# A change to a kernel

A Trainium2 kernel in raw Bass. Each change is traced through the code before it is run; then its result is given, and at the end why.

## The inputs

From the reference program:

~~~python
kernel_name = 'mk_adaln_ffn_d2_seqx_r4_87d449'
~~~

The reference program's inputs, by name, type and shape:

~~~text
x: float32 [64, 64, 1024]
cond_128: float32 [64, 128]
fside_S_0: float32 [64]
L0_cond_weight: float32 [64, 16, 9]
L0_cond_c_weight: float32 [64, 128]
L0_ffn_weight: float32 [1024, 1024]
L1_cond_W0: float32 [128, 128]
L1_cond_b0: float32 [128]
L1_cond_W1: float32 [128, 128]
L1_cond_b1: float32 [128]
L1_cond_W2: float32 [128, 8]
L1_cond_b2: float32 [8]
L1_cond_weight: float32 [8, 64, 64, 1]
L1_cond_bias_k: float32 [8, 64]
L1_ffn_W: float32 [1024, 1024]
L1_ffn_b: float32 [1024]
L1_ffn_A: float32 [1024, 32]
L1_ffn_Bmat: float32 [32, 1024]
L1_ffn_LiMEs: float32 [8, 32]
~~~

## The kernel

This version passes the check below. Parts that the changes do not touch are left out, as marked.

~~~python
from contextlib import ExitStack
import numpy as np
import concourse.bass as bass
from concourse import mybir
F32 = mybir.dt.float32
F16 = mybir.dt.float16
BF16 = mybir.dt.bfloat16
U32 = mybir.dt.uint32
I32 = mybir.dt.int32
ALU = mybir.AluOpType
ACT = mybir.ActivationFunctionType
AX = mybir.AxisListType
P = 128
B, CH, L = 64, 64, 1024
GRP, CG = 4, 16
TAPS = 9
PH = 8
MB = L // PH
MW = MB + 1
NT = B // 2
NL = L // P
HALF = L // 2
NK, HID = 8, 128
R, E = 32, 8
ZR = R + E
NTOK = B * CH
NANCH = NTOK // 2
NJ = NANCH // P
ZW = 64 + ZR
QMAX = 127.0
HALF_BIAS = 1536.0
MAGIC = 12582912.0 + 0x6600
# ... lines 33 to 40 left out
PACK = {}
PACK_W = 0
for _name, _n in (("condT", B), ("w_ctx", GRP * P), ("fside", GRP), ("mw0", HID), ("mw1", HID), ("mw2", NK), ("mb01", 2), ("mb2", NK),
                  ("w8", NL * E), ("a", NL * R), ("limes", R), ("mixb", CH), ("limes4", 4 * R)):
    PACK[_name] = slice(PACK_W, PACK_W + _n)
    PACK_W += _n
PACK_1 = PACK["w8"].start
def program(nc, x, x_phases, conv_taps, pack, w_nat, w_rows, w_q, mix_w, w_b, b_ffn, out):
    ctx = ExitStack()
    with ctx:
        ctx.enter_context(nc.allow_non_contiguous_dma(reason="small weights"))
        def sb(name, shape, dt):
            return ctx.enter_context(nc.sbuf_tensor(name, shape, dt))
        sems = {}
        def sem(name):
            if name not in sems:
                sems[name] = ctx.enter_context(nc.semaphore(name))
            return sems[name]
        def wait(eng, name, val):
            if val > 0:
                eng.wait_ge(sem(name), val)
        ffn_wT = sb("ffn_wT", [P, 2, NL, L], F16)
        wq_nat = ffn_wT[:, :, :, :].rearrange("p a c l -> p (a c l)").bitcast(F32)
# ... lines 64 to 70 stand in the diff
        mixT = sb("mixT", [P, NT, P], F32)
        mix_flat = mixT[:, :, :].rearrange("p a t -> p (a t)").bitcast(F16)
        zT = sb("zT", [P, NTOK], F32)
        agg = zT[:, 0:CH * 32].rearrange("b (i o) -> b i o", i=CH)
        x_in = sb("x_in", [P, 3, L], F32)
        x_ph = sb("x_ph", [P, 3, GRP * 2 * MW], F32)
        yb = sb("yb", [P, 2, 8, MB], F32)
        yv = sb("yv", [P, 8, MB], F32)
        yq_both = sb("yq_both", [P, 2, L], BF16)
        yq = yv[:, :, :].bitcast(F16).rearrange("p s (m w) -> p s m w", w=2)[:, :, :, 0]
        yqT = yq_both[:, :, :].rearrange("p a (s m) -> p a s m", s=PH)
        f_both = sb("f_both", [P, 2, L], F16)
        f16 = f_both[:, 0, :]
        abs_junk = f_both[:, 1, :].bitcast(BF16)
        x1 = sb("x1", [P, 2, L], F32)
        wst = sb("wst", [P, 2, L], F32)
        wsc_b = sb("wsc_b", [P, L], F32)
        bias_b = sb("bias_b", [P, L], F32)
        wsum_b = sb("wsum_b", [P, L], F32)
        row_bias = sb("row_bias", [P, L], F32)
        b_rank = row_bias[0:R, :]
        ident = sb("ident", [P, P], F32)
        identb = sb("identb", [P, P], BF16)
        identh = sb("identh", [P, P], F16)
        ones16 = sb("ones16", [P, 1], F16)
        ones_b = sb("ones_b", [P, P], BF16)
        conv_w = sb("conv_w", [P, GRP, 16 * CG], F32)
        pk = sb("pk", [P, PACK_W], F32)
        b_flat = sb("b_flat", [P, 256], F32)
        kw_flat = sb("kw_flat", [P, 256], F32)
        bias_flat = sb("bias_flat", [P, NL], F32)
        ybias = sb("ybias", [P, B, GRP], F32)
        agg_b = sb("agg_b", [B, CH], F32)
        mixb_row = sb("mixb_row", [NT, P], F32)
        row_ends = sb("row_ends", [NT, 3, P], F16)
        w_ends = sb("w_ends", [NL, 2, P], F16)
        b_ends = sb("b_ends", [P, 2, NL], F16)
        h0 = sb("h0", [HID, B], F32)
        h1 = sb("h1", [HID, B], F32)
# ... lines 110 to 117 stand in the diff
        wq_inv = sb("wq_inv", [P, NL], F32)
        z_w = sb("z_w", [P, NL, ZW], F16)
        z_col = sb("z_col", [P, 1], F32)
        scal = sb("scal", [P, 1], F32)
        s_max = sb("s_max", [P, 7], F32)
        s_top = sb("s_top", [7, 1], F32)
        s_exp = sb("s_exp", [P, 6], F32)
        s_up = sb("s_up", [P, 6], F32)
        s_down = sb("s_down", [P, 6], F32)
        w_part = sb("w_part", [P, NL], F32)
        w_sum = sb("w_sum", [P, NL], F32)
        w_max = sb("w_max", [P, 1], F32)
        w_top = sb("w_top", [1, 1], F32)
        w_exp = sb("w_exp", [P, 1], F32)
        w_up = sb("w_up", [P, 1], F32)
        w_down = sb("w_down", [P, 1], F32)
        rowmax = sb("rowmax", [P, 8], F32)
        chanmax = sb("chanmax", [8, CG], F32)
        chanmax_rep = sb("chanmax_rep", [8, PH, CG], F32)
        yscale = sb("yscale", [P, 8], F32)
        yinv = sb("yinv", [P, 8], F32)
        tok_junk = sb("tok_junk", [P, 8], F32)
# ... lines 140 to 148 left out
        b_parts = sb("b_parts", [3 * R + 5, L], F16)
# ... lines 150 to 157 left out
        pair_top = sb("pair_top", [P, PAIRS], F32)
        pair_inv = sb("pair_inv", [P, KEPT], F32)
        ratio = sb("ratio", [P, KEPT], F32)
        gsm = sb("gsm", [P, 6, NJ], F32)
        gmx = sb("gmx", [P, 8], F32)
        g_top = sb("g_top", [2, 1], F32)
        gate = yb[:, 0, :, :].rearrange("p n (j e) -> p n j e", e=E)
        top8 = yv[:, 0, :].rearrange("p (j e) -> p j e", e=E)
        gateT = wsc_b[:, 0:P]
        ps = ctx.enter_context(nc.psum_tensor("ps", [P, 8 * 512], F32))
        def bank(n, k=1):
            return ps[:, n * 512:(n + k) * 512]
        ps_conv, ps_mix, ps_tr, ps_small, ps_dense = bank(0, 2), bank(2, 2), bank(4), bank(5), bank(6, 2)
        ps_trh = ps_tr.bitcast(F16)
        ps_g = bank(2, 4)
        agg_dram = nc.dram_tensor("agg_scratch", [2, B, CH, 32], F32, kind="Internal").ap()
        ends_dram = nc.dram_tensor("ends_scratch", [3, NT, P], F16, kind="Internal").ap()
        rows_dram = nc.dram_tensor("rows_scratch", [4, L], F16, kind="Internal").ap()
        aggb_dram = nc.dram_tensor("aggb_scratch", [B * CH], F32, kind="Internal").ap()
        x1_dram = nc.dram_tensor("x1_scratch", [NT, P, L], F32, kind="Internal").ap()
        x2_dram = nc.dram_tensor("x2_scratch", [KEPT, P, L], F32, kind="Internal").ap()
        def acc_bank(t, h):
# ... lines 180 to 185 stand in the diff
            return bank(6 + h) if n % 2 == 0 else bank(h)
        def delta_bank(n, h):
            return bank(2 + 2 * (n % 2) + h)
        def pair_banks(j):
            return bank(6 + j % 2), bank(0), bank(7 - j % 2)
        def x2_slot(n):
            return (KEPT + n) % RING
        def xb(n):
            s = n % NXB
            if s == 0:
                return x_ph[:, 2, 0:L]
            if s < 4:
                return x_in[:, s - 1, :]
            return x1[:, s - 4, :] if s < 6 else wst[:, s - 6, :]
        stage_b = (row_bias[:, :], conv_w[:, :, :].rearrange("p g n -> p (g n)"))
        def t_stage(q, r):
            return wst[:, r, :] if q % 2 == 0 else stage_b[r]
        t_homes = (x_ph[:, :, :].rearrange("p s n -> p (s n)")[:, 0:2 * L].bitcast(F16), wqT_flat[:, NTOK:2 * NTOK],
                   mix_flat[:, 0:4 * L], mix_flat[:, 4 * L:8 * L])
        def t_home(q):
            return t_homes[q].rearrange("p (w r n) -> p w r n", w=2, r=2)
        def x_sum(i):
            return (bias_b, wsum_b)[i]
        s_homes = ((yq_both[:, :, :].rearrange("p a n -> p (a n)").bitcast(F16), f_both[:, :, :].rearrange("p a n -> p (a n)")),
                   (stage_b[1].bitcast(F16), wsc_b[:, :].bitcast(F16)))
        def s_home(j, i):
            return s_homes[j % 2][i].rearrange("p (s a n) -> p s a n", s=2, a=2)
        x_t = x.rearrange("(t b) c l -> t (b c) l", b=2)
        out_t = out.rearrange("(t b) c l -> t (b c) l", b=2)
        block = ctx.enter_context(nc.Block())
        @block.sync
        def _(sp):
            def load_wq(o):
                sp.dma_start(wq_nat[:, o * L:(o + 1) * L], w_q[o * P:(o + 1) * P, :]).then_inc(sem(f"wq_loaded{o}"), 16)
            def load_phases(t):
                wait(sp, "conv_ready", t - 2)
                sp.dma_start(x_ph[:, t % 3, :], x_phases[t]).then_inc(sem(f"ph_loaded{t % 3}"), 16)
            def load_x(t):
                wait(sp, "x1_ready", 2 * (t - 2))
                sp.dma_start(x_in[:, t % 3, :], x_t[t]).then_inc(sem(f"x_loaded{t % 3}"), 16)
            load_wq(0)
            sp.dma_start(pk[:, 0:PACK_1], pack[:, 0:PACK_1]).then_inc(sem("pack1_loaded"), 16)
            load_wq(1)
# ... lines 229 to 237 stand in the diff
            load_phases(1)
            load_wq(5)
            sp.dma_start(b_flat[:, :], w_b.rearrange("r (a l) -> (r a) l", a=4)).then_inc(sem("flat_loaded"), 16)
            sp.dma_start(kw_flat[:, :], mix_w.rearrange("k o i a -> (k o i a)").rearrange("(p n) -> p n", p=P)).then_inc(sem("flat_loaded"), 16)
            sp.dma_start(bias_flat[:, :], b_ffn.rearrange("(p n) -> p n", n=NL)).then_inc(sem("flat_loaded"), 16)
            load_wq(6)
            load_wq(7)
            load_x(0)
            load_phases(2)
            load_x(1)
            sp.dma_start(b_rank, w_b).then_inc(sem("b_loaded"), 16)
            load_phases(3)
            load_x(2)
            sp.wait_ge(sem("agg_ready"), 4)
            for h in range(2):
                sp.dma_start(agg_dram[h], agg[h * B:(h + 1) * B]).then_inc(sem("scratch_saved"), 16)
            sp.wait_ge(sem("scratch_saved"), 32)
            sp.wait_ge(sem("mixT_zeroed"), 2)
            for h in range(2):
                for e in range(2):
                    sp.dma_start(mixT[e * CH:(e + 1) * CH, :, e * CH + 32 * h:e * CH + 32 * h + 32],
                                 agg_dram[h].rearrange("(t e) i o -> e i t o", e=2)[e]).then_inc(sem("mixT_loaded"), 16)
            sp.wait_ge(sem("agg_b_ready"), 1)
            sp.dma_start(aggb_dram.rearrange("(b o) -> b o", o=CH), agg_b[:, :]).then_inc(sem("scratch_saved"), 16)
            sp.wait_ge(sem("scratch_saved"), 48)
            sp.dma_start(zT[64:ZW, :], aggb_dram.rearrange("(a n) -> a n", a=1).to_broadcast([ZR, NTOK])).then_inc(sem("agg_b_loaded"), 16)
# ... lines 264 to 318 left out
            for c in range(1, NT + 3):
# ... lines 320 to 333 left out
                if c == 2:
                    sp.dma_start(bias_b[:, :], b_ffn.rearrange("(a l) -> a l", a=1).to_broadcast([P, L])).then_inc(sem("bias_loaded"), 16)
# ... lines 336 to 352 left out
            fetch_x2(7)
            fetch_x1(6)
            fetch_x1(7)
            fetch_x2(8)
            fetch_x2(9)
            sp.wait_ge(sem("row_ends_ready"), 3)
            for i in range(3):
                sp.dma_start(ends_dram[i], row_ends[:, i, :]).then_inc(sem("scratch_saved"), 16)
            sp.wait_ge(sem("scratch_saved"), 128)
            for row, i in ((0, 0), (1, 0), (2, 1), (3, 2), (4, 2)):
                sp.dma_start(z_parts[3 * R + row:3 * R + row + 1, :], ends_dram[i:i + 1].rearrange("a t p -> a (t p)")).then_inc(sem("z_rows_loaded"), 16)
            for n in range(8, NT, 2):
                if n + 2 < NT:
                    fetch_x2(n + 2)
                    fetch_x2(n + 3)
                fetch_x1(n)
                fetch_x1(n + 1)
        @block.tensor
        def _(pe):
            mm, tr = nc.tensor.matmul, nc.tensor.transpose
            def wq_transposed(o):
                pe.wait_ge(sem("wq_rounded"), o + 1)
# ... lines 375 to 380 stand in the diff
                last.then_inc(sem("wqT_psum"), 1)
            def wq_scales_out(h):
                pe.wait_ge(sem("wq_rounded"), 4 * h + 4)
                pe.wait_ge(sem("agg_ready"), 4)
                if h == 0:
                    pe.wait_ge(sem("agg_b_ready"), 1)
# ... lines 387 to 402 stand in the diff
                wait(pe, f"ph_loaded{t % 3}", 16 * (t // 3 + 1))
                wait(pe, "yb_ready", t)
                xp = x_ph[:, t % 3, :].rearrange("p (g b m) -> p g b m", g=GRP, b=2)
                lo, hi = slice(0, P // 2), slice(P // 2, P)
                here, there = slice(0, MB), slice(1, MW)
                def part(g, o, k, w, view, first=False, last=False):
                    return mm(ps_conv[o, g * 2 * MB:(g + 1) * 2 * MB], conv_w[k, g, w.start + o.start:w.start + o.stop], xp[k, g, :, view],
                              start=first, stop=last, skip_group_check=True)
                for g in range(GRP):
                    if g == 2 and t > 3:
                        wait(pe, "f_ready", 2 * t - 4)
                    part(g, lo, slice(0, P), slice(P, 2 * P), here, first=g % 2 == 0)
                    part(g, hi, slice(0, P), slice(0, P), there, first=g % 2 == 0)
                for g in range(2):
                    part(g, lo, hi, slice(0, P), there, last=g == 1)
                    part(g + 2, lo, lo, slice(0, P), there, last=g == 1)
                    part(g, hi, lo, slice(P, 2 * P), here, last=g == 1)
                    last = part(g + 2, hi, hi, slice(P, 2 * P), here, last=g == 1)
                last.then_inc(sem("conv_ready"), 1)
            def z_done(c):
                return max(2 * (c // 2) - 4, 0)
            def row_total(t):
# ... lines 425 to 428 left out
                mm(ps_small[:, 140:141], ones_b[:, :], top, start=True, stop=True).then_inc(sem("total_psum"), 1)
            def tokens_out(t):
                wait(pe, "yv_ready", t + 1)
                wait(pe, "yqT_ready", t)
                if t == 0:
                    pe.wait_ge(sem("agg_ready"), 4)
                for s in range(8):
                    last = tr(ps_trh[:, s * P:(s + 1) * P], yq[:, s, :], identh[:, :])
                last.then_inc(sem("yqT_psum"), 1)
            def mix(t):
# ... lines 439 to 442 left out
                for k in range(NL):
                    for j in range(2):
                        for e in range(2):
                            b, l = slice(e * CH, (e + 1) * CH), k * P + j * 64
                            last = mm(bank(2 + e)[j * 64:(j + 1) * 64, k * CH:(k + 1) * CH], x1[b, t % 2, l:l + 64], mixT[b, t, b],
                                      start=True, stop=True)
                last.then_inc(sem("mix_ready"), 2)
            def int_product(t, h, lo=0, hi=PH):
                if lo == 0:
                    wait(pe, "yqT_ready", t + 1)
                    wait(pe, "f_ready", 2 * t - 1 + h)
                    if t == 0:
                        pe.wait_ge(sem("wqT_ready"), 4 * h + 4)
# ... lines 456 to 460 left out
                for p in range(lo, hi):
                    last = mm(acc_bank(t, h), yqT[:, t % 2, p, :], wqT[:, p, h * HALF:(h + 1) * HALF], start=p == 0, stop=p == PH - 1)
                if hi == PH:
                    last.then_inc(sem("acc_ready"), 1)
            def max_rows(t):
                wait(pe, "rowmax_ready", t + 1)
                wait(pe, "bound_ready", 2 * (t - 3) + 1)
                tr(ps_small[0:8, 0:P], rowmax[:, :], ident[:, :]).then_inc(sem("rowmaxT_ready"), 1)
            def max_back(t):
                wait(pe, "chanmax_ready", t + 1)
                tr(ps_small[:, 128:136], chanmax_rep[:, :, :].rearrange("p a c -> p (a c)"), ident[0:8, 0:8]).then_inc(sem("max_psum"), 1)
            def z_bias_sums():
                pe.wait_ge(sem("z_w_ready"), 1)
                for n, c in ((0, 0), (1, 64)):
                    for k in range(NL):
                        last = mm(bank(7)[64:ZW, 0:1], z_w[:, k, c:c + ZR], ones16[:, 0:1],
                                  start=n == 0 and k == 0, stop=n == 1 and k == NL - 1)
                last.then_inc(sem("z_col_psum"), 1)
            def rank_pair(t):
# ... lines 480 to 487 left out
                for k in range(NL):
                    mm(rank[0:ZW, 0:2 * P], z_w[:, k, :], x2_cols[:, s:s + 2, 0, k, :], start=k == 0, stop=False, skip_group_check=True)
                for k in range(NL):
                    o = 64 * (k % 2)
                    last = mm(rank[o:o + ZR, 0:2 * P], z_w[:, k, 0:ZR], x2_cols[:, s:s + 2, 1, k, :],
                              start=False, stop=k >= NL - 2, skip_group_check=True)
                last.then_inc(sem("z_psum"), 1)
            anchors = zT.rearrange("p (j a e) -> p j a e", a=P, e=2)
            def logits_out(j):
                wait(pe, "z_ready", 2 * j + 2)
                if j == 0:
                    pe.wait_ge(sem("gate_w_ready"), 1)
                    pe.wait_ge(sem("limesT_ready"), 1)
                o = 256 + j * 2 * E
                return mm(ps_small[:, o:o + 2 * E], anchors[0:ZR, j, :, 1], gate_w[:, :], start=True, stop=True)
            def dense(n, h, lo=0, hi=NL):
# ... lines 504 to 513 left out
                    wait(pe, "folded", 2 * n - 3 + h)
                o = dense_bank(n, h)
                for k in range(lo, hi):
                    for i, (a, w) in enumerate(((0, 0), (0, 1), (1, 0))):
                        last = mm(o, x2_cols[:, x2_slot(n), a, k, :], ffn_wT[:, w, k, h * HALF:(h + 1) * HALF],
                                  start=k == 0 and i == 0, stop=k == NL - 1 and i == 2)
                if hi == NL:
                    last.then_inc(sem("dense_ready"), 1)
            def warm(n):
                for _ in range(n):
                    mm(bank(3)[:, 0:P], identb[:, :], identb[:, :], start=True, stop=True)
            pe.wait_ge(sem("ident_ready"), 2)
            warm(24)
            pe.wait_ge(sem("pack1_loaded"), 16)
            for g in range(GRP):
                last = mm(ps_small[:, 128 + g * B:128 + (g + 1) * B], pk[:, PACK["w_ctx"]][:, g * P:(g + 1) * P],
                          pk[:, PACK["condT"]], start=True, stop=True)
            last.then_inc(sem("ctx_psum"), 1)
            mm(bank(2)[:, 0:B], pk[:, PACK["mw0"]], pk[:, PACK["condT"]], start=True, stop=True).then_inc(sem("mlp_psum"), 1)
            warm(4)
            pe.wait_ge(sem("h_act"), 1)
            mm(bank(2)[:, 64:64 + B], pk[:, PACK["mw1"]], h0[:, :], start=True, stop=True).then_inc(sem("mlp_psum"), 1)
# ... lines 536 to 558 stand in the diff
            tokens_out(0)
            wq_scales_out(0)
            max_back(1)
            wq_transposed(5)
            wq_transposed(6)
            int_product(0, 0)
            wq_transposed(7)
            wq_scales_out(1)
            pe.wait_ge(sem("s_max_ready"), 7)
            pe.wait_ge(sem("yinv_ready"), 2)
            tr(ps_small[0:7, 160:288], s_max[:, :], ident[:, :]).then_inc(sem("s_top_psum"), 1)
            conv(2)
            pe.wait_ge(sem("s_top_ready"), 1)
            mm(ps_small[:, 300:307], s_top[:, 0:1].to_broadcast([7, P]), ident[0:7, 0:7], start=True, stop=True).then_inc(sem("s_top_psum"), 1)
            int_product(0, 1)
            tokens_out(1)
            pe.wait_ge(sem("s_scale_ready"), 1)
            max_rows(2)
            max_back(2)
            logits_at = {c: [] for c in range(W_BOUND + 2, NT)}
            j = 0
            for c in logits_at:
# ... lines 581 to 583 left out
            for c in range(3, NT):
                conv(c)
                mix(c - 3)
                if c == W_BOUND + 1:
                    wait(pe, "yinv_ready", c)
                    pe.wait_ge(sem("w_top_ready"), 1)
                    mm(ps_small[:, 300:301], w_top[:, 0:1].to_broadcast([1, P]), ident[0:1, 0:1], start=True, stop=True).then_inc(sem("w_top_psum"), 1)
# ... lines 591 to 606 left out
                if c == W_BOUND:
                    pe.wait_ge(sem("w_max_ready"), 1)
                    wait(pe, "yinv_ready", c + 1)
                    tr(ps_small[0:1, 160:288], w_max[:, :], ident[:, :]).then_inc(sem("w_top_psum"), 1)
# ... lines 611 to 614 left out
                if c == W_TURN:
                    pe.wait_ge(sem("w_sum_ready"), NL)
                    tr(rank_bank(0)[0:NL, 256:256 + P], w_sum[:, :], ident[:, :]).then_inc(sem("w_top_psum"), 1)
# ... lines 618 to 645 left out
            tr(ps_small[0:2, 0:P], gmx[:, 0:2], ident[:, :]).then_inc(sem("g_top_psum"), 1)
            dense(2, 0, 3, 6)
            pe.wait_ge(sem("g_top_ready"), 1)
            mm(ps_small[:, 128:130], g_top[:, 0:1].to_broadcast([2, P]), ident[0:2, 0:2], start=True, stop=True).then_inc(sem("g_top_psum"), 1)
# ... lines 650 to 653 left out
            tr(ps_g[:, 0:P], gate[:, 7, :, :].rearrange("p j e -> p (j e)"), ident[:, :]).then_inc(sem("gateT_psum"), 1)
            dense(3, 0, 3, 8)
            pe.wait_ge(sem("gateT_ready"), 1)
            for i in range(4):
                for k in range(4):
                    q = slice(k * 32, (k + 1) * 32)
                    last = mm(bank(2 + k)[0:R, i * P:(i + 1) * P], limes_n[q, i, :], gateT[q, :], start=True, stop=True)
            last.then_inc(sem("pmix_psum"), 1)
# ... lines 662 to 664 left out
            tr(ps_small[0:NT, 0:R], z_max[:, :], ident[0:R, 0:R]).then_inc(sem("z_top_psum"), 1)
            dense(4, 1, 0, 4)
            pe.wait_ge(sem("z_top_ready"), 1)
            for i in range(2):
                last = mm(ps_small[:, 128 + i * NT:128 + (i + 1) * NT], z_col4[:, i:i + 1].to_broadcast([NT, P]), ident[0:NT, 0:NT], start=True, stop=True)
            last.then_inc(sem("z_top_psum"), 1)
            dense(4, 1, 4, 8)
            def delta(n):
# ... lines 673 to 679 left out
                for h in range(2):
                    last = mm(delta_bank(n, h), z_parts[:, t * P:(t + 1) * P], b_parts[:, h * HALF:(h + 1) * HALF], start=True, stop=True)
                last.then_inc(sem("delta_ready"), 1)
# ... lines 683 to 690 left out
            def product(b, left, right, fresh):
                for k in range(4):
                    for i, (a, w) in enumerate(((0, 0), (0, 1), (1, 0))):
                        last = mm(b, left(a, k), right(w, k), start=fresh and k == 0 and i == 0, stop=k == 3 and i == 2, skip_group_check=True)
                last.then_inc(sem("prod_ready"), 1)
# ... lines 696 to 726 left out
                product(sum_c, x2_part(n1, 1), w_part_of(1, 0), True)
                for n in deltas[5]:
                    delta(n)
                pe.wait_ge(sem("pair_folded"), 7 * j + 5)
                product(sum_a, x2_part(n2, 1), t_part(1, 0), False)
            dense(5, 0)
            dense(5, 1)
            pair(0, ((0, 1), (2,), (3,), (4,), (5,), ()))
            for j in range(1, PAIRS - 1):
                pair(j, ((2 * j + 4,), (2 * j + 5,), (), (), (), ()))
            pair(PAIRS - 1, ((), (NT - 4,), (), (NT - 3,), (NT - 2,), (NT - 1,)))
        @block.scalar
        def _(act):
            A = nc.scalar.activation
            def wq_out(o):
                act.wait_ge(sem("wqT_psum"), o + 1)
                A(wqT[:, :, o * P:(o + 1) * P], bank(6 + o % 2).bitcast(F16).rearrange("p (e c) -> p e c", e=PH),
                  ACT.Copy, bias=-HALF_BIAS).then_inc(sem("wqT_ready"), 1)
            def wsc_out(h):
                act.wait_ge(sem("wsc_psum"), h + 1)
                A(wsc_b[:, h * HALF:(h + 1) * HALF], bank(2 + h), ACT.Copy).then_inc(sem("wsc_ready"), 1)
# ... lines 748 to 754 stand in the diff
                wait(act, "x1sum_ready", t)
                wait(act, "w_abs_ready", min(t + 3 - W_ABS, NL))
                wait(act, "w_sum_ready", min(t + 3 - W_SUMS, NL))
                A(abs_junk[:, :], x1[:, t % 2, :], ACT.Abs, accum_out=x1sum[:, t % 2:t % 2 + 1]).then_inc(sem("x1sum_ready"), 1)
            def tokens_sb(t):
                wait(act, "yqT_psum", t + 1)
                wait(act, "acc_ready", 2 * (t - 1))
                A(yqT[:, t % 2, :, :].rearrange("m p (s c) -> m s p c", s=8),
                  ps_trh.rearrange("m (s p c) -> m s p c", s=8, p=PH), ACT.Copy, bias=-HALF_BIAS).then_inc(sem("yqT_ready"), 1)
            def high(t, h):
                wait(act, "mix_ready", 2 * t + 1 + h)
                if h == 0:
                    wait(act, "t_ready", 2 * t + 2)
                    if t >= RING:
                        act.wait_ge(sem("z_psum"), (t - RING) // 2 + 1)
                        act.wait_ge(sem(f"x2_moved{t % RING}"), 16 * (t // RING))
                A(x2_cols[:, t % RING, 0, :, h * CH:(h + 1) * CH], bank(2 + h).rearrange("p (c t) -> p c t", c=NL),
                  ACT.Copy, scale=t_up[:, t % 4:t % 4 + 1]).then_inc(sem("hi_ready"), 1)
            def scale_rows(t):
                wait(act, "yinv_ready", t + 1)
                wait(act, "yqT_psum", t)
                for s in range(8):
                    last = A(yv[:, s, :], yb[:, t % 2, s, :], ACT.Copy, scale=yinv[:, s:s + 1], bias=MAGIC)
                last.then_inc(sem("yv_ready"), 1)
            def w_abs(k):
                act.wait_ge(sem(f"w_loaded{k % 2}"), 16 * (k // 2 + 1))
                act.wait_ge(sem("x1sum_ready"), k + W_ABS - 2)
                A(abs_junk[:, :], wst[:, k % 2, :], ACT.Abs, accum_out=w_part[:, k:k + 1]).then_inc(sem("w_abs_ready"), 1)
            def w_sums(k):
                act.wait_ge(sem("ws_loaded"), 16 * (k + 1))
                act.wait_ge(sem("x1sum_ready"), k + W_SUMS - 2)
                A(abs_junk[:, :], row_bias[:, :], ACT.Copy, accum_out=w_sum[:, k:k + 1]).then_inc(sem("w_sum_ready"), 1)
            def w_high(k):
                act.wait_ge(sem("w_scale_ready"), 2)
                act.wait_ge(sem(f"w_loaded{k % 2}"), 16 * ((NL + k) // 2 + 1))
                A(ffn_wT[:, 0, k, :], wst[:, k % 2, :], ACT.Copy, scale=w_up[:, 0:1]).then_inc(sem("w_hi_ready"), 1)
            def t_scale(q, rs=(0, 1)):
                act.wait_ge(sem(f"t_loaded{q % 2}"), 32 * (q // 2 + 1))
                for r in rs:
                    A(t_stage(q, r), t_stage(q, r), ACT.Copy, scale=w_up[:, 0:1]).then_inc(sem("t_scaled"), 1)
            def t_high(q):
# ... lines 796 to 802 left out
                for r in range(2):
                    A(t_home(q)[:, 0, r, :], t_stage(q, r), ACT.Copy).then_inc(sem("t_hi_ready"), 1)
            def normalized(n):
# ... lines 806 to 809 left out
                A(cols, cols, ACT.Copy, scale=ratio[:, t:t + 1]).then_inc(sem("norm_ready"), 1)
            def s_high(j):
                wait(act, "prod_ready", 7 * (j - 2) + 5 if j >= 2 else 0)
                if j == 0:
                    act.wait_ge(sem("acc_ready"), 2 * NT)
                    act.wait_ge(sem("x1_ready"), 2 * NT)
                if j == 1:
                    act.wait_ge(sem("t_lo_ready"), 8)
                    act.wait_ge(sem("pmix_psum"), 1)
                for i in (1, 0):
                    act.wait_ge(sem("s_sum_ready"), 6 * j + (4 if i else 6))
                    A(s_home(j, i)[:, :, 0, :], x_sum(i)[:, :].rearrange("p (s n) -> p s n", s=2), ACT.Copy).then_inc(sem("s_hi_ready"), 1)
            def z_bias(k):
                if k == 0:
                    act.wait_ge(sem("agg_b_loaded"), 32)
                    act.wait_ge(sem("z_col_ready"), 1)
                cols = zT[64:ZW, k * 1024:(k + 1) * 1024]
                A(cols, cols, ACT.Copy, scale=z_col[64:ZW, :]).then_inc(sem("z_bias_ready"), 1)
            mb01 = pk[:, PACK["mb01"]]
            act.wait_ge(sem("mlp_psum"), 1)
            A(h0[:, :], bank(2)[:, 0:B], ACT.Gelu, bias=mb01[:, 0:1]).then_inc(sem("h_act"), 1)
            act.wait_ge(sem("mlp_psum"), 2)
            A(h1[:, :], bank(2)[:, 64:64 + B], ACT.Gelu, bias=mb01[:, 1:2]).then_inc(sem("h_act"), 1)
            act.wait_ge(sem("att_logits_ready"), 2)
# ... lines 834 to 852 stand in the diff
            wsc_out(0)
            wq_out(5)
            wq_out(6)
            scale_rows(1)
            wq_out(7)
            wsc_out(1)
            tokens_sb(1)
            scale_rows(2)
            act.wait_ge(sem("s_scale_ready"), 2)
            act.wait_ge(sem("z_w_zeroed"), 1)
            A(z_w[:, :, 0:R], pk[:, PACK["a"]].rearrange("p (k r) -> p k r", k=NL), ACT.Copy, scale=s_up[:, 1:2]).then_inc(sem("rank_hi_ready"), 1)
            A(z_w[:, :, R:ZR], pk[:, PACK["w8"]].rearrange("p (k r) -> p k r", k=NL), ACT.Copy, scale=s_up[:, 0:1]).then_inc(sem("rank_hi_ready"), 1)
            for c in range(3, NT):
                row_sums(c - 3)
                if 0 <= c - W_ABS < NL:
                    w_abs(c - W_ABS)
                if 0 <= c - W_SPLIT < NL:
                    w_high(c - W_SPLIT)
                if 0 <= c - W_SUMS < NL:
                    w_sums(c - W_SUMS)
                if 0 <= c - W_SUMS - NL < 2:
                    t_scale(0, (c - W_SUMS - NL,))
                high(c - 3, 0)
                high(c - 3, 1)
                if c == 4:
                    act.wait_ge(sem("z_col_psum"), 1)
                    A(z_col[64:ZW, :], bank(7)[64:ZW, 0:1], ACT.Copy).then_inc(sem("z_col_ready"), 1)
                if 4 <= c < 8:
                    z_bias(c - 4)
                if c == 8:
                    act.wait_ge(sem("b_loaded"), 16)
                    for n in (0, 2):
                        A(b_parts[n * R:(n + 1) * R, :], b_rank, ACT.Copy, scale=s_up[0:R, 3:4]).then_inc(sem("rank_hi_ready"), 1)
# ... lines 886 to 904 left out
            A(gate[:, 3], gate[:, 2], ACT.Exp).then_inc(sem("gate_exp_ready"), 1)
            act.wait_ge(sem("gate_in_ready"), 2)
            A(gate[:, 5], gate[:, 5], ACT.Exp, scale=-2.0).then_inc(sem("gate_exp_ready"), 1)
# ... lines 908 to 910 left out
            A(gateT, bank(2)[:, 0:P], ACT.Copy).then_inc(sem("gateT_ready"), 1)
            t_high(3)
            def z_high(i, k):
                act.wait_ge(sem("z_scaled"), i + 1)
                for n in range(2):
                    A(z_parts[n * R:(n + 1) * R, k * 1024:(k + 1) * 1024], zT[0:R, k * 1024:(k + 1) * 1024], ACT.Copy).then_inc(sem("z_high"), 1)
            def store(n, cols=slice(0, L), parts=7):
# ... lines 918 to 949 left out
            store(NT - 1, slice(HALF, L), 5)
# ... lines 951 to 955 left out
        def _(pool):
            g = nc.gpsimd
            g.memset(ident[:, :], 0.0).then_inc(sem("ident_zero"), 1)
# ... lines 959 to 961 left out
            for m in (ident, identb, identh):
# ... lines 963 to 989 left out
            def t_sums(q):
                pool.wait_ge(sem("t_scaled"), 2 * q + 2)
                r0, r1 = t_stage(q, 0), t_stage(q, 1)
                lo, hi = slice(0, HALF), slice(HALF, L)
# ... lines 994 to 1010 left out
            def s_sums(j):
                pool.wait_ge(sem("s_sum_ready"), 6 * j + 2)
                a, b = x_sum(0), x_sum(1)
                lo, hi = slice(0, HALF), slice(HALF, L)
# ... lines 1015 to 1035 left out
            t_low(1)
            t_low(2)
            pool.wait_ge(sem("gate_ready"), 1)
            t_sums(3)
            x_sums(0)
            t_low(3)
            s_sums(0)
            s_low(0)
            for j in range(1, PAIRS):
                x_sums(j)
                s_sums(j)
                s_low(j)
        @block.vector
        def _(dve):
            v = nc.vector
            chain = [0]
            def link(ins):
                chain[0] += 1
                ins.then_inc(sem("vector_chain"), 1)
                dve.wait_ge(sem("vector_chain"), chain[0])
            dve.wait_ge(sem("ident_ready"), 2)
# ... lines 1057 to 1063 stand in the diff
                v.tensor_reduce(wq_max[:, o:o + 1], wq_nat[:, o * L:(o + 1) * L], AX.X, ALU.max, apply_absolute_value=True).then_inc(sem("wq_max_ready"), 1)
            def wq_scales(o):
                dve.wait_ge(sem("wq_max_ready"), o + 1)
                v.tensor_scalar(wq_scale[:, o:o + 1], wq_max[:, o:o + 1], 1.0 / QMAX, 1e-30, ALU.mult, ALU.max).then_inc(sem("wq_scale_ready"), 1)
            def wq_inverse(o):
                dve.wait_ge(sem("wq_scale_ready"), o + 1)
                v.reciprocal(wq_inv[:, o:o + 1], wq_scale[:, o:o + 1]).then_inc(sem("wq_inv_ready"), 1)
            def wq_round(o):
                dve.wait_ge(sem("wq_inv_ready"), o + 1)
                s = wq_nat[:, o * L:(o + 1) * L]
                v.tensor_scalar(s, s, wq_inv[:, o:o + 1], MAGIC, ALU.mult, ALU.add).then_inc(sem("wq_rounded"), 1)
            def channel_bias():
                dve.wait_ge(sem("ctx_psum"), 1)
                link(v.tensor_tensor(ybias[:, :, :].rearrange("p b g -> p g b"), ps_small[:, 128:128 + GRP * B].rearrange("p (g b) -> p g b", g=GRP),
                                pk[:, PACK["fside"]].unsqueeze(2).to_broadcast([P, GRP, B]), ALU.add))
            def attention_logits():
                dve.wait_ge(sem("mlp_psum"), 3)
                v.tensor_tensor(att[:, :], bank(2)[0:B, 128:128 + NK], pk[0:B, PACK["mb2"]], ALU.add).then_inc(sem("att_logits_ready"), 1)
                dve.wait_ge(sem("att_logits_ready"), 1)
                v.tensor_reduce(att_s[:, 0:1], att[:, :], AX.X, ALU.max, negate=True).then_inc(sem("att_logits_ready"), 1)
            def attention():
# ... lines 1085 to 1091 stand in the diff
                dve.wait_ge(sem("flat_loaded"), 48)
                dve.wait_ge(sem("agg_b_ready"), 1)
                for n, src in enumerate((pk[:, PACK["w8"]], pk[:, PACK["a"]], pk[0:E, PACK["limes"]], b_flat[:, :], bias_flat[:, :],
                                         agg_b[:, :], kw_flat[:, :])):
                    v.tensor_reduce(s_max[0:{2: E, 5: B}.get(n, P), n:n + 1], src, AX.X, ALU.max, apply_absolute_value=True).then_inc(sem("s_max_ready"), 1)
            def small_scales():
                dve.wait_ge(sem("s_top_psum"), 2)
                link(v.tensor_scalar(scal[:, 0:1], ps_small[:, 306:307], 1.0, None, ALU.mult))
                link(v.tensor_scalar(s_exp[:, :], ps_small[:, 300:306], 1e-20, None, ALU.max))
                link(v.tensor_scalar(s_exp[:, :].bitcast(U32), s_exp[:, :].bitcast(U32), EXPMASK, None, ALU.bitwise_and))
                v.tensor_scalar(s_up[:, :].bitcast(I32), s_exp[:, :].bitcast(I32), -1.0, float((254 + TOP) << 23), ALU.mult, ALU.add).then_inc(sem("s_scale_ready"), 1)
                v.tensor_scalar(s_down[:, :].bitcast(I32), s_exp[:, :].bitcast(I32), float(-(TOP << 23)), None, ALU.add).then_inc(sem("s_scale_ready"), 1)
                dve.wait_ge(sem("s_scale_ready"), 2)
            def rank_weights():
                dve.wait_ge(sem("rank_hi_ready"), 2)
                v.scalar_tensor_tensor(z_w[:, :, 64:64 + R], pk[:, PACK["a"]].rearrange("p (k r) -> p k r", k=NL), s_up[:, 1:2],
                                       z_w[:, :, 0:R], ALU.mult, ALU.subtract)
                v.scalar_tensor_tensor(z_w[:, :, 64 + R:64 + ZR], pk[:, PACK["w8"]].rearrange("p (k r) -> p k r", k=NL), s_up[:, 0:1],
                                       z_w[:, :, R:ZR], ALU.mult, ALU.subtract).then_inc(sem("z_w_ready"), 1)
            def delta_weights():
                dve.wait_ge(sem("rank_hi_ready"), 4)
                v.scalar_tensor_tensor(b_parts[R:2 * R, :], b_rank, s_up[0:R, 3:4], b_parts[0:R, :], ALU.mult, ALU.subtract).then_inc(sem("b_parts_ready"), 1)
                v.tensor_scalar(limes_n[:, :, :].rearrange("p i r -> p (i r)"), pk[:, PACK["limes4"]], s_up[:, 2:3], 2.0 ** -(TOP + 1), ALU.mult, ALU.mult).then_inc(sem("b_parts_ready"), 1)
            def conv_bias(t):
                wait(dve, "conv_ready", t + 1)
                wait(dve, "yv_ready", t - 1)
                v.tensor_tensor(yb[:, t % 2, :, :].rearrange("p (b g) m -> p b g m", b=2), ps_conv.rearrange("p (g b m) -> p b g m", g=GRP, b=2),
                                ybias[:, 2 * t:2 * t + 2, :].unsqueeze(3).to_broadcast([P, 2, GRP, MB]), ALU.add).then_inc(sem("yb_ready"), 1)
# ... lines 1120 to 1123 left out
            def chan_max(t):
# ... lines 1125 to 1127 left out
                v.tensor_tensor(chanmax_rep[:, :, :], ps_small[0:8, 0:P].rearrange("p (a c) -> p a c", a=PH),
                                chanmax[:, :].unsqueeze(1).to_broadcast([8, PH, CG]), ALU.max).then_inc(sem("chanmax_ready"), 1)
# ... lines 1130 to 1155 left out
            def low(t, h):
                wait(dve, "hi_ready", 2 * t + h + 1)
                cols = slice(h * CH, (h + 1) * CH)
                v.scalar_tensor_tensor(x2_cols[:, t % RING, 1, :, cols], bank(2 + h).rearrange("p (k t) -> p k t", k=NL),
# ... lines 1160 to 1176 left out
            def pair_scales():
                each = t_down[:, 0:KEPT].rearrange("p (j e) -> p j e", e=2)
                link(v.tensor_tensor(pair_top[:, :], each[:, :, 0], each[:, :, 1], ALU.max))
                link(v.tensor_scalar(pair_down[:, :].rearrange("p (j e) -> p j e", e=2), pair_top[:, :].unsqueeze(2).to_broadcast([P, PAIRS, 2]),
# ... lines 1181 to 1309 left out
            link(v.tensor_tensor(h_log, h_log, bias_b[:, 0:E].unsqueeze(1).to_broadcast([P, NJ, E]), ALU.add))
# ... lines 1311 to 1323 left out
            v.tensor_tensor(lg, lg, gsm[:, 0, :].unsqueeze(2).to_broadcast([P, NJ, E]), ALU.subtract).then_inc(sem("gate_in_ready"), 1)
# ... lines 1325 to 1327 left out
            link(v.tensor_tensor(pr, ex, gsm[:, 2, :].unsqueeze(2).to_broadcast([P, NJ, E]), ALU.mult))
            for j in range(NJ):
                last = v.max(top8[:, j, :], pr[:, j, :])
            link(last)
            v.tensor_tensor(mk, pr, top8[:, :, 1:2].to_broadcast([P, NJ, E]), ALU.subtract).then_inc(sem("gate_in_ready"), 1)
# ... lines 1333 to 1339 left out
            v.tensor_tensor(gt, wt, gsm[:, 5, :].unsqueeze(2).to_broadcast([P, NJ, E]), ALU.mult).then_inc(sem("gate_ready"), 1)
# ... lines 1341 to 1343 left out
            def z_mixed(i, k):
                dve.wait_ge(sem("pmix_psum"), 1)
                zk = zT[0:R, k * 1024:(k + 1) * 1024].rearrange("p (a e) -> p a e", e=2)
                link(v.tensor_tensor(zk, zk, ps_g[0:R, k * 512:(k + 1) * 512].unsqueeze(2).to_broadcast([R, 512, 2]), ALU.mult))
# ... lines 1348 to 1366 left out
            def ends():
                dve.wait_ge(sem("agg_b_loaded"), 32)
                v.tensor_scalar(row_ends[:, 0, :], mixb_row[:, :], z_col4[:, 3:4], None, ALU.mult).then_inc(sem("row_ends_ready"), 1)
                v.tensor_scalar(row_ends[:, 2, :], z_col4[:, 2:3].to_broadcast([NT, P]), s_down[0:NT, 4:5], None, ALU.mult).then_inc(sem("row_ends_ready"), 1)
                dve.wait_ge(sem("row_ends_ready"), 2)
                v.scalar_tensor_tensor(row_ends[:, 1, :], mixb_row[:, :], z_col4[:, 3:4], row_ends[:, 0, :], ALU.mult, ALU.subtract).then_inc(sem("row_ends_ready"), 1)
            def z_scale(k):
                zk = zT[0:R, k * 1024:(k + 1) * 1024].rearrange("p (t c) -> p t c", c=P)
                v.tensor_tensor(zk, zk, z_up[0:R, 8 * k:8 * k + 8].unsqueeze(2).to_broadcast([R, 8, P]), ALU.mult).then_inc(sem("z_scaled"), 1)
# ... lines 1376 to 1449 left out
def kernel(**inputs):
# ... lines 1451 to 1470 left out
    rows = dict(
# ... lines 1472 to 1476 left out
        mb2=_np.broadcast_to(f["L1_cond_b2"], (B, NK)),
# ... lines 1478 to 1483 left out
    laid = dict(x=f["x"], x_phases=phases.reshape(NT, P, GRP * 2 * MW), conv_taps=taps.reshape(P, GRP, 16 * CG), pack=pack,
                w_nat=f["L1_ffn_W"], w_rows=f["L1_ffn_W"].T, w_q=f["L0_ffn_weight"], mix_w=f["L1_cond_weight"], w_b=f["L1_ffn_Bmat"], b_ffn=f["L1_ffn_b"])
# ... lines 1486 to 1491 left out
    args.append(nc.dram_tensor("out", (B, CH, L), F32, kind="ExternalOutput").ap())
# ... lines 1493 to 1495 left out
~~~

## The check

Each version is built for the chip and then run in the instruction-level simulator with its race detector on. The run must end, and the outputs must be finite and agree with the reference within bounds. A version can fail by a data race, a semaphore race, a deadlock, NaN or inf, wrong values, a read of memory that it has not written, or a refusal by the build. The simulator fills memory that was never written with NaN and refuses most reads of bytes that still belong to an earlier tile. The race detector takes semaphore waits and drains, with what follows from them, as order. Queue order serves between TensorE's matmuls and transposes, except in the row-tile case below; on another engine it does not order a compute instruction's write after an earlier compute instruction's read, whatever the distance. It also counts as data races, when nothing orders them, two engines on one PSUM bank and 32-partition quadrant, reads included; two matmuls from different row tiles of one tiling mode into one bank and quadrant; and two Pool instructions in which different Q7 cores both read or both write the same 16 partitions, the cores being counted from each operand's start partition. A wait on an engine's compute instruction covers its earlier compute instructions. Most reads of SBUF or PSUM bytes last written under another tensor's name are refused, padding included.

## Change 1, to the kernel above

~~~diff
--- before.py
+++ after.py
@@ -64,7 +64,7 @@
         ring = sb("ring", [P, RING, L], F32)
         ring_flat = ring[:, :, :].rearrange("p s l -> p (s l)")
         x2_cols = ring_flat.bitcast(F16).rearrange("p (s h c t) -> p s h c t", s=RING, h=2, c=NL)
-        kw = [ring_flat[32 * g:32 * g + NK, 2 * L:4 * L] for g in range(2)]
+        kw = [ring_flat[32 * g:32 * g + NK, 2 * L:3 * L] for g in range(4)]
         wqT = sb("wqT", [P, PH, L], BF16)
         wqT_flat = wqT[:, :, :].rearrange("p a l -> p (a l)").bitcast(F16)
         z_parts = wqT_flat[0:3 * R + 5, 0:NTOK]
@@ -110,8 +110,8 @@
         att = sb("att", [B, NK], F32)
         att_e = sb("att_e", [B, NK], F32)
         att_s = sb("att_s", [B, 4], F32)
-        att2 = sb("att2", [B, 2, 32], F32)
-        attT = sb("attT", [2 * 32, B], F32)
+        att4 = sb("att4", [B, 4, 32], F32)
+        attT = sb("attT", [4 * 32, B], F32)
         set_mask = sb("set_mask", [P, 8], F32)
         wq_max = sb("wq_max", [P, NL], F32)
         wq_scale = sb("wq_scale", [P, NL], F32)
@@ -180,6 +180,8 @@
             if t == 0:
                 return bank(2 + h)
             return bank(6) if h == 0 and t < NT - 2 else bank(h)
+        def agg_bank(g):
+            return bank((6, 7, 3, 4)[g])
         def rank_bank(t):
             return bank(7) if t < NT - 4 else ps_tr
         def dense_bank(n, h):
@@ -229,9 +231,9 @@
             load_phases(0)
             sp.dma_start(conv_w[:, :, :], conv_taps).then_inc(sem("conv_w_loaded"), 16)
             load_wq(2)
-            for g in range(2):
-                sp.dma_start(kw[g].rearrange("k (q n) -> k q n", q=4),
-                             mix_w.rearrange("k (q g o) i a -> g k q (o i a)", q=4, g=2)[g]).then_inc(sem("kw_loaded"), 16)
+            for g in range(4):
+                sp.dma_start(kw[g].rearrange("k (h n) -> k h n", h=2),
+                             mix_w.rearrange("k (h g o) i a -> g k h (o i a)", h=2, g=4)[g]).then_inc(sem("kw_loaded"), 16)
             load_wq(3)
             sp.dma_start(pk[:, PACK_1:PACK_W], pack[:, PACK_1:PACK_W]).then_inc(sem("pack2_loaded"), 16)
             load_wq(4)
@@ -375,6 +377,8 @@
                 if o == 0:
                     pe.wait_ge(sem("ident_ready"), 3)
                 wait(pe, "wqT_ready", o - 1)
+                if o == 2:
+                    pe.wait_ge(sem("agg_ready"), 2)
                 q = wq_nat[:, o * L:(o + 1) * L].bitcast(F16).rearrange("p (m e w) -> p e m w", e=PH, w=2)
                 for e in range(PH):
                     last = tr(bank(6 + o % 2).bitcast(F16)[:, e * P:(e + 1) * P], q[:, e, :, 0], identh[:, :])
@@ -387,16 +391,13 @@
                 for o in range(4 * h, 4 * h + 4):
                     last = mm(ps_mix[:, o * P:(o + 1) * P], wq_scale[:, o:o + 1].to_broadcast([P, P]), ident[:, :], start=True, stop=True)
                 last.then_inc(sem("wsc_psum"), 1)
-            def agg_weights(jj):
-                if jj:
-                    pe.wait_ge(sem("agg_ready"), 2)
-                else:
-                    pe.wait_ge(sem("attT_ready"), 1)
-                    pe.wait_ge(sem("kw_loaded"), 32)
+            def agg_weights():
+                pe.wait_ge(sem("attT_ready"), 1)
+                pe.wait_ge(sem("kw_loaded"), 64)
+                pe.wait_ge(sem("wqT_ready"), 2)
                 for h in range(2):
-                    for g in range(2):
-                        q = 2 * h + jj
-                        last = mm(bank(3 + g)[h * B:(h + 1) * B, :], attT[32 * g:32 * g + NK, :], kw[g][:, q * 512:(q + 1) * 512], start=True, stop=True)
+                    for g in range(4):
+                        last = mm(agg_bank(g)[h * B:(h + 1) * B, :], attT[32 * g:32 * g + NK, :], kw[g][:, h * 512:(h + 1) * 512], start=True, stop=True)
                         if h:
                             last.then_inc(sem("agg_psum"), 1)
             def conv(t):
@@ -536,23 +537,22 @@
             warm(4)
             pe.wait_ge(sem("h_act"), 2)
             mm(bank(2)[0:B, 128:128 + NK], h1[:, :], pk[:, PACK["mw2"]], start=True, stop=True).then_inc(sem("mlp_psum"), 1)
-            warm(16)
+            warm(8)
             pe.wait_ge(sem("conv_w_loaded"), 16)
             conv(0)
             wq_transposed(0)
             pe.wait_ge(sem("att_ready"), 1)
-            tr(bank(2)[0:64, 192:192 + B], att2[:, :, :].rearrange("b g k -> b (g k)"), ident[0:B, 0:B]).then_inc(sem("mlp_psum"), 1)
+            tr(bank(2)[:, 192:192 + B], att4[:, :, :].rearrange("b g k -> b (g k)"), ident[0:B, 0:B]).then_inc(sem("mlp_psum"), 1)
             wq_transposed(1)
             warm(16)
             max_rows(0)
             conv(1)
             max_back(0)
-            agg_weights(0)
+            agg_weights()
             wq_transposed(2)
             pe.wait_ge(sem("pack2_loaded"), 16)
             mm(bank(2)[0:B, 256:256 + CH], attT[0:NK, :], pk[0:NK, PACK["mixb"]], start=True, stop=True).then_inc(sem("mlp_psum"), 1)
             tr(bank(2)[0:R, 384:384 + E], pk[0:E, PACK["limes"]], ident[0:E, 0:E]).then_inc(sem("mlp_psum"), 1)
-            agg_weights(1)
             wq_transposed(3)
             wq_transposed(4)
             max_rows(1)
@@ -748,7 +748,7 @@
             def agg_out(j):
                 act.wait_ge(sem("agg_psum"), j + 1)
                 A(agg[:, :, 8 * j:8 * j + 8].rearrange("b i o -> b o i"),
-                  bank(3 + j % 2).rearrange("b (o i) -> b o i", o=8), ACT.Copy).then_inc(sem("agg_ready"), 1)
+                  agg_bank(j).rearrange("b (o i) -> b o i", o=8), ACT.Copy).then_inc(sem("agg_ready"), 1)
             def row_sums(t):
                 wait(act, "x1_ready", 2 * t + 2)
                 wait(act, "total_psum", t - 1)
@@ -834,19 +834,19 @@
             A(att_e[:, :], att[:, :], ACT.Exp, bias=att_s[:, 0:1]).then_inc(sem("att_exp_ready"), 1)
             wq_out(0)
             act.wait_ge(sem("mlp_psum"), 4)
-            A(attT[:, :], bank(2)[0:64, 192:192 + B], ACT.Copy).then_inc(sem("attT_ready"), 1)
+            A(attT[:, :], bank(2)[:, 192:192 + B], ACT.Copy).then_inc(sem("attT_ready"), 1)
             wq_out(1)
             agg_out(0)
             agg_out(1)
             scale_rows(0)
             wq_out(2)
+            agg_out(2)
+            agg_out(3)
             act.wait_ge(sem("mlp_psum"), 5)
             act.wait_ge(sem("mlp_psum"), 6)
             A(agg_b[:, :], bank(2)[0:B, 256:256 + CH], ACT.Copy).then_inc(sem("agg_b_ready"), 1)
             act.wait_ge(sem("gate_w_zeroed"), 1)
             A(gate_w[0:R, E:2 * E], bank(2)[0:R, 384:384 + E], ACT.Copy).then_inc(sem("limesT_ready"), 1)
-            agg_out(2)
-            agg_out(3)
             wq_out(3)
             wq_out(4)
             tokens_sb(0)
@@ -1057,7 +1057,7 @@
             v.memset(gate_w[:, :], 0.0).then_inc(sem("gate_w_zeroed"), 1)
             dve.wait_ge(sem("gate_w_zeroed"), 1)
             v.tensor_copy(gate_w[R:ZR, 0:E], ident[R:ZR, R:ZR]).then_inc(sem("gate_w_ready"), 1)
-            link(v.memset(att2[:, :, :], 0.0))
+            link(v.memset(att4[:, :, :], 0.0))
             link(v.tensor_reduce(set_mask[:, :], ident[:, :].rearrange("p (s c) -> p s c", c=CG), AX.X, ALU.add))
             def wq_maxima(o):
                 dve.wait_ge(sem(f"wq_loaded{o}"), 16)
@@ -1085,7 +1085,7 @@
                 dve.wait_ge(sem("att_exp_ready"), 1)
                 link(v.tensor_reduce(att_s[:, 1:2], att_e[:, :], AX.X, ALU.add))
                 link(v.reciprocal(att_s[:, 2:3], att_s[:, 1:2]))
-                v.tensor_scalar(att2[:, :, 0:NK], att_e[:, :].unsqueeze(1).to_broadcast([B, 2, NK]), att_s[:, 2:3], None, ALU.mult).then_inc(sem("att_ready"), 1)
+                v.tensor_scalar(att4[:, :, 0:NK], att_e[:, :].unsqueeze(1).to_broadcast([B, 4, NK]), att_s[:, 2:3], None, ALU.mult).then_inc(sem("att_ready"), 1)
             def small_maxima():
                 link(v.memset(s_max[:, :], 0.0))
                 dve.wait_ge(sem("pack2_loaded"), 16)
~~~

### Trace

1. Hunks in order.
 - `kw`: four [8, L] views at partitions 0, 32, 64, 96 of ring columns 2L to 3L, instead of two [8, 2L] views.
 - `att2` [B,2,32] becomes `att4` [B,4,32]; `attT` grows from 64 to 128 partitions.
 - New `agg_bank(g)`: banks 6, 7, 3, 4.
 - SP: four kw DMAs, so `kw_loaded` reaches 64.
 - `wq_transposed(2)` gains a wait for `agg_ready` 2.
 - `agg_weights` becomes one call of 8 matmuls. It waits for `attT_ready` 1, `kw_loaded` 64 and `wqT_ready` 2.
 - PE program: `warm(8)`, a wider transpose into bank 2, and `agg_weights(1)` removed.
 - ACT: `agg_out` reads `agg_bank(j)`; the `attT` copy covers 128 partitions; `agg_out(2)` and `agg_out(3)` move ahead of `agg_b`.
 - DVE: memset and scaling of `att4`.

2. Does the regrouping keep each weight in its column? `kw_flat` gives 128·256 = 32768 elements; with k = 8 that leaves 4096 per k, which is 64 output channels of 64 inputs.
 - Before: channel = 16q + 8g + o with q = 2h + jj, so channel = 32h + 16jj + 8g + o, and `agg_psum` counted j = 2jj + g. Thus channel = 32h + 8j + o.
 - Now: "k (h g o) i a" with h=2, g=4 gives channel = 32h + 8g + o.
 - `last.then_inc(sem("agg_psum"), 1)` fires for g = 0..3 at h = 1, so j = g.
 - `agg[:, :, 8 * j:8 * j + 8]` at partitions 64h receives channels 32h+8j to 32h+8j+7, the same layout. `kw[g]` is 2·512 = 1024 wide, equal to L, and the slice `h * 512:(h + 1) * 512` picks the right half.

3. Are the operands legal? Row starts 32g reach 96, with K = 8, and both `attT[32 * g:32 * g + NK, :]` and `kw[g]` start at the same partition. The Trainium skill's TensorE page gives 0/32/64/96 as tile positions, and the program's `limes_n[q, i, :]` matmul with k = 3 already starts both operands at 96. The output has 64 partitions at 0 or 64 and 512 fp32 columns, exactly one bank. The transpose has 64 input partitions and 128 columns, giving [128, 64] with `ident[0:B, 0:B]`: consistent.

4. Are all bytes written before use? `att4` is zeroed over all 128 columns by the linked memset, then `att4[:, :, 0:NK]` receives [B,4,8] from a broadcast of the same shape. The transpose waits for `att_ready`, which covers DVE's earlier memset. ACT copies all 128 partitions from bank 2 after `mlp_psum` 4 (three MLP matmuls, then the transpose). Each matmul reads rows 32g to 32g+7 of `attT`, all written. The kw rows come from four complete DMAs: 4·16 = 64, the full count, so no partial count can satisfy the wait. Ring columns 3L to 4L are simply no longer staged. Later ACT writes to that slot come after ACT has itself waited for `agg_psum` 4.

5. Does the wider transpose collide in bank 2, quadrants 2 and 3? Earlier readers there are ACT's two Gelus over `bank(2)[:, 0:B]` and `[:, 64:64 + B]`. PE has passed `h_act` 2 before the logits matmul, hence before the transpose. DVE's logits read precedes `att_ready`. After it, the next bank-2 write is the mixb matmul, behind `agg_weights`, which waits for `attT_ready`; the ACT read is finished by then.

6. Banks 6 and 7 are the new risk, shared with the weight transposes. `wq_transposed(0)` fills bank 6 and `wq_transposed(1)` bank 7; `wq_out(0)` and `wq_out(1)` read them. `agg_weights` has `pe.wait_ge(sem("wqT_ready"), 2)`, so both reads are complete before the first matmul. Then `wq_transposed(2)` overwrites bank 6: `pe.wait_ge(sem("agg_ready"), 2)` holds it until `agg_out(0)` and `agg_out(1)` have read 6 and 7. `wq_transposed(3)` in bank 7 follows in PE order and inherits that wait. It also needs `wqT_ready` 2, while `wq_transposed(4)` needs `wqT_ready` 3, so bank 6 is free of `wq_out(2)`.

7. Are banks 3 and 4 overwritten before `agg_out(2)` and `agg_out(3)`? After `agg_weights`, PE writes bank 6, bank 2, bank 7, bank 6, then `max_rows(1)` in bank 5. `tokens_out(0)` writes bank 4, after `pe.wait_ge(sem("agg_ready"), 4)`. `wq_scales_out` and `int_product(0, 1)`, which reach bank 3, come later on PE. So both reads precede any overwrite. The remaining warm-ups write bank 3 before `agg_weights` and no other engine reads that result.

8. Row tiles: could two tiles of one mode meet in a bank and quadrant? Row tile 32g writes only `agg_bank(g)`, four distinct banks; h = 0 and h = 1 use the same row tile with disjoint quadrants. The neighbours in banks 3, 6 and 7 are full 128-row operations, a different tiling mode, and queue order serves them. `start=True` at h = 1 clears bits only in quadrants 2 and 3. While ACT reads bank 6 at `agg_psum` 1, PE is writing banks 7, 3 and 4, so nothing collides.

9. Is there a cycle? ACT order: `wq_out(0)`, `attT`, `wq_out(1)`, `agg_out(0)`, `agg_out(1)`, `scale_rows(0)`, `wq_out(2)`, `agg_out(2)`, `agg_out(3)`, `agg_b`, limes.
 - PE reaches `agg_weights` after `wq_transposed(1)` and the bank-2 transpose, so `attT_ready` and `wqT_ready` 2 are attainable.
 - `agg_psum` reaches 4 at once, so the first two `agg_out` calls run and release `wq_transposed(2)`.
 - `scale_rows(0)` needs `yinv`, whose `max_back(0)` is earlier on PE.
 - `wq_out(2)` needs `wqT_psum` 3, which PE supplies without needing `scale_rows`.
 - The moved `agg_out` calls need only `agg_psum` 3 and 4, already met. `mlp_psum` 5 and 6 follow `wq_transposed(2)`.
 - `tokens_out(0)` then finds `agg_ready` 4. DVE's full order is left out, but `agg_b_ready` gains no unmet condition.

10. Semaphores and removed waits: `agg_psum` is incremented by PE alone, `agg_ready` by ACT alone, both in order. The removed `agg_ready` 2 wait in `agg_weights(1)` protected reuse of banks 3 and 4; with one pass over four banks there is no reuse. SP's `agg_ready` 4 still means four finished copies.

11. Space: `att4` adds 256 bytes per partition, and `attT` keeps 256 bytes per partition. RING and some allocations are left out, so the total cannot be formed; the growth is small.

12. Weighing: no fault was found. The riskiest access is the aggregate matmuls into banks 6 and 7, closed by the `wqT_ready` 2 wait before and the `agg_ready` 2 wait in `wq_transposed(2)` after. The remaining doubt is the unseen SBUF total. The forecast is that this version passes.

Verdict before the run: it passes the check (chance of passing: 90 in 100).

### Result

The version failed with a data race.

~~~text
PsumBankConflict: PSUM bank conflict (core 0): PE WRITE(ps) and the earlier Activation READ(ps) both use PSUM bank 2, partitions 0-31, and nothing orders them: the earlier instruction is Activation instruction #21 and engine PE is only synchronized with Activation instructions through #20.
Prior Instruction I-5796 : ACT Activation wait:S[gate_w_zeroed]>=1 out=[dt.float32@gate_w_set+8:[[16, 32], [1, 8]]] in=[dt.float32@ps_set+1408:[[4096, 32], [1, 8]], 0, 1, 0] func=ActivationFunctionType.Copy  update:S[limesT_ready]++1
Current Instruction I-771 :  PE Matmult wait:S[agg_b_ready]>=1 out=[dt.float32@ps_set+1024:[[4096, 128], [1, 128]]] in=[dt.float32@ident_set:[[128, 128], [1, 128]], dt.float32@wq_scale_set:[[8, 128], [0, 128]]] start_tensor_calc=True stop_tensor_calc=True tile_size=(128, 128) tile_position=(0, 0) 
~~~

## Trying a fix

Activation instruction #21 is the limes copy: it waits for `gate_w_zeroed`, reads `bank(2)[0:R, 384:384 + E]` (1408 = 1024 + 384) and raises `limesT_ready`. The PE matmul writes bank 2 from 1024, 128 columns: it is o = 0 of `wq_scales_out(0)`. The bytes differ, but the bank and partitions 0-31 are shared. Its waits are `agg_ready` 4 and `agg_b_ready` 1. Before the change `agg_out(2)` and `agg_out(3)` followed the limes copy, so `agg_ready` 4 covered it. The change moved both ahead of the `agg_b` copy, so the best cover is `agg_b_ready`, through #20. The repair must order PE after #21. A wait for `limesT_ready` 1 beside the `agg_b_ready` wait does so and keeps the moved calls; later bank 2 writers inherit it in PE order.

~~~diff
--- before.py
+++ after.py
@@ -389,4 +389,5 @@
                 if h == 0:
                     pe.wait_ge(sem("agg_b_ready"), 1)
+                    pe.wait_ge(sem("limesT_ready"), 1)
                 for o in range(4 * h, 4 * h + 4):
                     last = mm(ps_mix[:, o * P:(o + 1) * P], wq_scale[:, o:o + 1].to_broadcast([P, P]), ident[:, :], start=True, stop=True)
~~~

The limes copy raises `limesT_ready` once, so a wait for 1 puts its read before every `wq_scales_out` matmul. It needs `mlp_psum` 6, issued earlier on PE, and `gate_w_zeroed`, from the start of the DVE program, so no cycle arises. Bank 4 stays covered by `agg_ready` 4, and the SP and `small_maxima` readers of `agg_b` wait on `agg_b_ready`. The remaining risk is a left-out line that also leaned on the old ACT order, or a second hidden fault. Chance of passing: 88 in 100.

The patched version passed the check.

The run confirms that the added wait closes the reported conflict and that no second fault follows under the check; the patched version was not run on a chip. The patch cures the fault. It keeps the moved `agg_out` calls and restores the order between the limes copy and `wq_scales_out(0)` that the change took away. "Its waits are `agg_ready` 4 and `agg_b_ready` 1" omits one: `wq_scales_out(0)` also waits for `wq_rounded` 4.

## Why change 1 failed

By the check's rule a wait on an engine's compute instruction covers that engine's earlier compute instructions. Before the change `agg_ready` 4 came from a copy behind the limes copy, so `pe.wait_ge(sem("agg_ready"), 4)` protected bank 2 as well. PE's other printed waits on ACT do not help: `wq_transposed(4)` needs `wqT_ready` 3, from `wq_out(2)`, which is also earlier than the limes copy.

A run on a chip could also go wrong (not run). The Trainium skill's PSUM page says TensorE writing and ScalarE reading one bank and quadrant at once raises an error and mostly returns wrong data. Moreover, the `o` = 3 matmul writes columns 384 to 511, so a late copy would read weight scales instead of the transposed limes.

The trace in hindsight. Step 10 went wrong. It says "SP's `agg_ready` 4 still means four finished copies" and treats only the deleted `agg_ready` 2 wait as lost protection. The count was right, but what else that count ordered was never asked. Step 9 had already listed the new ACT order with "limes" last, and used it only to look for a cycle.

Step 7 names `wq_scales_out` as a later PE write but tests it only for bank 3 against the `agg_out` reads. Step 5 follows bank 2 only as far as the mixb matmul, leaving the two ACT reads after it and their next overwriter untested. Step 12 accordingly ranks the wrong access as riskiest.

The printed code sufficed: `ps_mix` is `bank(2, 2)`, and the limes copy signals only `limesT_ready`, for which PE's first printed wait in the failing version is in `logits_out`.

To carry over. When a change moves an instruction that increments a semaphore earlier on its queue, list the instructions it jumped over and check, for every wait on that semaphore, whether their reads and writes of shared memory, PSUM banks included, are still covered by that wait or by another.
